# A change to a kernel

A Trainium2 kernel in Tile. Each change is traced through the code before it is run; then its result is given, and at the end why.

## The inputs

From the reference program:

~~~python
kernel_name = 'mk_conv_preact_d4_conv_nhwc128_a823c6'
~~~

The reference program's inputs, by name, type and shape:

~~~text
x: float32 [4, 56, 56, 128]
L0_conv_wq: float32 [128, 128]
L0_conv_bq: float32 [128]
L0_conv_wk: float32 [128, 128]
L0_conv_bk: float32 [128]
L0_conv_wv: float32 [128, 128]
L0_conv_bv: float32 [128]
L0_conv_wo: float32 [128, 128]
L0_conv_bo: float32 [128]
L0_conv_w1: float32 [128, 512]
L0_conv_b1: float32 [512]
L0_conv_w2: float32 [512, 128]
L0_conv_b2: float32 [128]
L0_conv_g1: float32 [128]
L0_conv_be1: float32 [128]
L0_conv_g2: float32 [128]
L0_conv_be2: float32 [128]
L1_conv_w_in: float32 [128, 512]
L1_conv_conv_w: float32 [3, 3, 1, 256]
L1_conv_conv_b: float32 [256]
L1_conv_w_xproj: float32 [256, 40]
L1_conv_w_dt: float32 [8, 256]
L1_conv_b_dt: float32 [256]
L1_conv_A_log: float32 [256, 16]
L1_conv_D_param: float32 [256]
L1_conv_ln_w: float32 [256]
L1_conv_ln_b: float32 [256]
L1_conv_w_out: float32 [256, 128]
L2_conv_kernel: float32 [3, 3, 128, 128]
L2_conv_bias: float32 [128]
L2_conv_offset_w: float32 [3, 3, 128, 18]
L2_conv_offset_b: float32 [18]
L3_conv_wq: float32 [128, 128]
L3_conv_bq: float32 [128]
L3_conv_wk: float32 [128, 128]
L3_conv_bk: float32 [128]
L3_conv_wv: float32 [128, 128]
L3_conv_bv: float32 [128]
L3_conv_wo: float32 [128, 128]
L3_conv_bo: float32 [128]
L3_conv_w1: float32 [128, 512]
L3_conv_b1: float32 [512]
L3_conv_w2: float32 [512, 128]
L3_conv_b2: float32 [128]
L3_conv_g1: float32 [128]
L3_conv_be1: float32 [128]
L3_conv_g2: float32 [128]
L3_conv_be2: float32 [128]
~~~

## The kernel

This version passes the check below. Parts that the changes do not touch are left out, as marked.

~~~python
import math
from contextlib import ExitStack
import numpy as np
import concourse.bass as bass
import concourse.tile as tile
from concourse import mybir
from concourse._compat import with_exitstack
F32 = mybir.dt.float32
F32R = mybir.dt.float32r
I32 = mybir.dt.int32
AF = mybir.ActivationFunctionType
ALU = mybir.AluOpType
AX = mybir.AxisListType
PSUM = bass.MemoryType.PSUM
DRAM = bass.MemoryType.DRAM
P = 128
HW = 56
# ... lines 18 to 21 left out
DK = P // NH
SCALE = 1.0 / math.sqrt(DK)
WS = 7
# ... lines 25 to 60 left out
    at, n = {}, 0
    for name, w in cols:
        at[name] = (n, w)
        n += w
    return at, n
class _Net:
# ... lines 67 to 93 left out
        self.xs = [wp.tile([P, L], F32, tag=f"x{i}", name=f"x{i}") for i in range(2)]
# ... lines 95 to 97 left out
        at, n = _offsets(COLS[layer])
# ... lines 99 to 156 left out
    def swin_prepare(self, layer):
        nc, w = self.nc, self.w[layer]
        boe = self.keep.tile([P, 1], F32, tag=f"boe_{layer}", name=f"boe_{layer}")
        with self.tc.tile_pool(name=f"prep_{layer}", bufs=1, space=PSUM) as ps:
            p = ps.tile([P, 512], F32, tag="mm", name="prep")
# ... lines 162 to 164 left out
    def window_pieces(self, wi):
        r0 = wi * WS + SHIFT
        cut = min(WS, HW - r0)
        rows = [(0, cut, r0)] + ([(cut, WS, 0)] if cut < WS else [])
        cc = HW - ((NWIN - 1) * WS + SHIFT)
        cols = [(0, NWIN - 1, 0, WS, SHIFT), (NWIN - 1, NWIN, 0, cc, HW - cc), (NWIN - 1, NWIN, cc, WS, 0)]
        for ra, rb, y in rows:
# ... lines 172 to 176 left out
    def windows(self, layer, x, x1, gn, sb, bank):
# ... lines 178 to 205 left out
        def keys(t):
            pk = later.pop(("k", t))[:, :BAND].rearrange("p (w k) -> p w k", k=n1)
            for h in range(NH):
                rows = slice(h * DK, (h + 1) * DK)
                nc.scalar.activation(kb[t % 2][rows, :, h, :], pk[rows], AF.Identity, bias=w["bk"][rows])
# ... lines 211 to 232 left out
        def normalize(t):
# ... lines 234 to 236 left out
            for j in range(2):
                rows = slice(64 * j, 64 * j + 64)
                nc.gpsimd.tensor_tensor(pz[t % 2][rows, :, j, :n1], s[rows], d[rows, :, None].to_broadcast([64, ng, n1]), ALU.mult)
# ... lines 240 to 248 left out
        def weigh(t):
            at, v = later.pop(("at", t)), later.pop(("v", t))
            po = bank("pwo")
            for r in range(NPR):
                for h in range(NH):
                    rows = slice(h * DK, (h + 1) * DK)
                    nc.tensor.matmul(po[rows, r * P : (r + 1) * P], lhsT=v[:, r * P + h * DK : r * P + (h + 1) * DK], rhs=at[:, r, h * P : (h + 1) * P], start=True, stop=True)
# ... lines 256 to 264 left out
    def attention(self, layer, b, x1, oT, sb):
# ... lines 266 to 284 left out
        with tc.manual_schedule():
# ... lines 286 to 297 left out
            def maxima_out(i, bank, tb):
# ... lines 299 to 301 left out
                ng = tb.tile([P, 2, NH], F32, tag="ng", name="ng")
                nc.vector.tensor_reduce(ng[:, :nb], mx[:, i : i + nb], AX.X, ALU.max, negate=True)
                yield
                n4 = tb.tile([P, 2, P], F32, tag="n4", name="n4")
# ... lines 306 to 313 left out
                hi = tb.tile([P, 2 * P], F32R, tag="hi", name="hi")
# ... lines 315 to 317 left out
            with tc.tile_pool(name="ap_sb", bufs=2) as tb, tc.tile_pool(name="ap_ps", bufs=8, space=PSUM) as ps:
                bank = lambda name: ps.tile([P, 512], F32, tag="mm", name=name)
                of_windows = self.windows(layer, x, x1, self.group_norm(b, tb, bank), tb, bank)
                self.table_of_both()
                ln = {}
                def center(c):
                    (pc,) = self.ln_center([x1[:, part((c + 3) % NCK)]], bank)
                    sq = tb.tile([P, 2, CH], F32, tag="ln_sq", name="ln_sq")
# ... lines 326 to 398 left out
                rows = [maxima_out(i, bank, tb) for i in (0, 2)]
                for _ in range(3):
                    for r in rows:
                        next(r)
            with tc.tile_pool(name="at_sb", bufs=2) as tb, tc.tile_pool(name="at_ps", bufs=2, space=PSUM) as ps:
                bank = lambda name: ps.tile([P, 512], F32, tag="mm", name=name, bufs=7)
# ... lines 405 to 407 left out
                def maxima(h, short):
# ... lines 409 to 421 left out
                    while undone and all(not t or t[0][0] >= undone[0] + size[undone[0]] for t in todo):
                        outs.append(maxima_out(undone.pop(0), bank, tb))
# ... lines 424 to 440 left out
                def score(g, h):
# ... lines 442 to 445 left out
                    if (g, p) not in es:
                        es[g, p] = tb.tile([P, 2, CH], F32, tag="e", name="e", bufs=12)
                    nc.tensor.matmul(t[:, :CH], lhsT=ks[head(h), k * KB : (k + 1) * KB], rhs=qs[head(h), part(qc)], start=False, stop=True)
                    nc.scalar.activation(es[g, p][:nk, j, :], t[:nk, :CH], AF.Exp, scale=SCALE)
                def summed(g, p):
                    qc, k = divmod(g, NKB)
                    nk = min(KB, L - k * KB)
                    if k == 0:
                        if qc not in sums:
                            sums[qc] = tb.tile([P, NH, CH], F32, tag="es", name="es")
# ... lines 456 to 461 left out
                def values(g):
# ... lines 463 to 470 left out
                    if k in by_ones(qc):
                        pd = bank("pd")
                        ones(nk, src, pd)
                        if k == by_ones(qc)[0]:
                            m["rest"] = tb.tile([P, CH], F32, tag="rest", name="rest")
# ... lines 476 to 480 left out
                    if k == NKB - 1:
                        m["ou"] = tb.tile([P, CH], F32, tag="ou", name="ou", bufs=1)
# ... lines 483 to 497 left out
                for g in range(ng + 8):
# ... lines 499 to 504 left out
                    first = (2 * p, 2 * p + 1)
# ... lines 506 to 508 left out
                    if g < ng:
                        maxima(early_max, True)
                        maxima(late_max, False)
                        for h in first:
                            shifted(g, h)
                        for h in first:
                            score(g, h)
                        summed(g, p)
                    if g < ng:
# ... lines 518 to 520 left out
                        maxima(first[0], False)
                        score(g, late_max)
                        maxima(first[1], False)
# ... lines 524 to 532 left out
    def swin_attention(self, layer, b, s1):
# ... lines 534 to 536 left out
        with self.tc.tile_pool(name="sw2", bufs=1) as s2:
# ... lines 538 to 549 left out
    def mlp(self, layer, b, x1, oT, last, alone):
        nc, tc, w, x = self.nc, self.tc, self.w[layer], self.x_of(b)
        with tc.tile_pool(name="mlp", bufs=2) as sb, tc.tile_pool(name="mlp_ps", bufs=1, space=PSUM) as ps:
            bank = lambda name, tag="mm": ps.tile([P, 512], F32, tag=tag, name=name, bufs={"mm": 6 if alone else 2, "pc": 2 if alone else 1}[tag])
# ... lines 554 to 587 left out
                    nc.tensor.matmul(m["py", n][:, :CH], lhsT=w["w2"][:, f * P : (f + 1) * P], rhs=h[:, f, :], start=(f == 0), stop=(f == 3))
            def store(n):
                del m["h", n]
                nc.vector.scalar_tensor_tensor(x[:, cols(n)], m.pop(("py", n))[:, :CH], w["b2"], x2[:, cols(n)], ALU.add, ALU.add)
# ... lines 592 to 641 left out
    def mamba_conv(self, b, s1, made, alone):
# ... lines 643 to 645 left out
        with tc.tile_pool(name="mc", bufs=2, reuse_waits="tile") as sb, tc.tile_pool(name="mc_ps", bufs=1, space=PSUM) as ps:
            bank = lambda name, tag="mm": ps.tile([P, 512], F32, tag=tag, name=name, bufs={"mm": 6 if alone else 2, "pc": 2 if alone else 1}[tag])
# ... lines 648 to 654 left out
            def diagonals():
                for i in range(KK):
                    nc.vector.tensor_scalar_mul(dg[:, i, :], self.ident, w["conv_w"][:, i : i + 1])
# ... lines 658 to 688 left out
            def rows(c):
                m["px", c] = bank("px")
                for j in range(2):
                    nc.tensor.matmul(m["px", c][:NX, :CH], lhsT=w["w_xproj"][:, j * NX : (j + 1) * NX], rhs=xa[:, j, part(c)], start=(j == 0), stop=(j == 1))
            def rows_out(c):
                m["xd", c] = sb.tile([NX, CH], F32, tag="xd", name="xd", bufs=3)
# ... lines 695 to 726 left out
                    f(c, *args)
                    return True
            def both(c, ks):
                taps(c, ks)
                conv(c, ks)
            normed(0)
            normed(1)
            for c in range(2):
                inputs(c)
                inputs_out(c)
                yield 1.8
            diagonals()
            normed(2)
            for c in range(NCK + 3):
                if do(delta, c - 2):
                    yield 1.7
                do(silu, c - 1)
                do(delta_out, c - 2)
                do(normed, c + 3)
                do(one_more, c - 3)
                if do(inputs, c + 2):
                    yield 1.8
                do(inputs_out, c + 2)
                if do(both, c, range(0, 3)):
                    yield 2.6
                if do(rows, c - 1):
                    yield 1.7
                do(rows_out, c - 1)
                if do(both, c, range(3, 6)):
                    yield 2.6
                do(logarithm, c - 3)
                do(exponential, c - 2)
                if do(both, c, range(6, KK)):
                    yield 2.6
                do(step_sizes, c - 3)
    def direction(self, t, d, r, n):
        a = t.rearrange("p j (h w) -> p j h w", w=HW)
        if d % 2 == 1:
            a = a.rearrange("p j h w -> p j w h")
        if d < 2:
            return a[:, :, r : r + n, :]
        return a[:, :, HW - r - n : HW - r, :][:, :, ::-1, ::-1]
    def mamba_scan(self, b, xa, ya, s1):
        nc, tc, w = self.nc, self.tc, self.w["L1"]
        A = self.A.rearrange("p (j n) -> p j n", n=NST)
        dmask, halves = self.w["C"]["dmask"][:TK, :], self.w["C"]["halves"][:YR, :]
        with tc.tile_pool(name="ms", bufs=2, reuse_waits="tile") as sb, tc.tile_pool(name="ms_ps", bufs=2, space=PSUM, reuse_waits="tile") as ps, tc.manual_schedule():
            carry = sb.tile([P, 2, 4, NST, 2], F32, tag="carry", name="carry", bufs=1)
            nc.vector.memset(carry, 0.0)
            das = [sb.tile([P, 2, NST, RW], F32, tag=f"da{i}", name=f"da{i}", bufs=1) for i in range(3)]
            for da in das:
                nc.gpsimd.memset(da[:, :, :, 0:2], 0.0)
            x2 = sb.tile([64 + NX, SC], F32R, tag="x2", name="x2", bufs=1)
            nc.gpsimd.memset(x2.bitcast(F32), 0.0)
            made, plan, soon = {}, {}, {}
            def at(t, f, plan=plan):
                plan.setdefault(t, []).append(f)
            def bank(name):
                return ps.tile([P, 512], F32, tag="mm", name=name)
            def chunk(c):
                m = made["c", c] = {}
                first = 32 * c
                def load():
                    m["xd"] = sb.tile([NX, SC], F32, tag="xd", name="xd", bufs=1)
                    nc.sync.dma_start(m["xd"], self.xd_d[b][:, c * SC : (c + 1) * SC])
                    m["dl"] = sb.tile([P, 2, SC], F32, tag="dl", name="dl")
                    nc.sync.dma_start(m["dl"], self.dl_d[b][:, :, c * SC : (c + 1) * SC])
                def split(k):
                    return k.rearrange("k (s t) -> k s t", t=TB)
                def high():
                    m["xs"] = sb.tile([NX, SC // TB, 4, TB], F32, tag="xs", name="xs", bufs=1)
                    m["xh"] = sb.tile([NX, SC], F32R, tag="xh", name="xh", bufs=1)
                    nc.scalar.copy(m["xh"], m["xd"])
                    for g in (0, 2):
                        nc.scalar.copy(m["xs"][:, :, g, :], split(m["xh"].bitcast(F32)))
                def low():
                    nc.gpsimd.tensor_tensor(m["xs"][:, :, 1, :], split(m["xd"]), split(m["xh"].bitcast(F32)), ALU.subtract)
                def low2():
                    nc.scalar.copy(m["xs"][:, :, 3, :], m["xs"][:, :, 1, :])
                def both():
                    nc.scalar.copy(x2[:NX], m["xd"])
                    nc.scalar.copy(split(x2[64 : 64 + NX]), m["xs"][:, :, 1, :])
                at(first - 32, load)
                at(first - 22, high)
                at(first - 20, low)
                at(first - 18, low2)
                at(first - 14, both)
            def rows(s):
                m = made["r", s] = {}
                first = 16 * s
                src = made["c", s // 2]
                where = (s % 2) * 2 * HW
                def b_rows(r):
                    m["pb"] = bank("pbt")
                    for tb in range(2):
                        nc.tensor.transpose(
                            m["pb"][:TK, tb * NX : (tb + 1) * NX], src["xs"][:, (s % 2) * 4 + 2 * r + tb].rearrange("k g t -> k (g t)"), self.ident[:NX, :NX]
                        )
                def b_diag(r, tb):
                    t = m[r, tb] = sb.tile([TK, NST, TB], F32R, tag="dgb", name="dgb", bufs=6)
                    nc.vector.tensor_tensor(
                        t,
                        m["pb"][:TK, tb * NX + DTR : tb * NX + DTR + NST][:, :, None].to_broadcast([TK, NST, TB]),
                        dmask[:, None, :].to_broadcast([TK, NST, TB]),
                        ALU.mult,
                    )
                def c_spread(k):
                    if k == 0:
                        m["cb"] = sb.tile([P, NST, 2 * HW], F32, tag="cb", name="cb")
                    m["pc", k] = bank("pcb")
                    for i in range(4):
                        r = DTR + NST + 4 * k + i
                        nc.tensor.matmul(
                            m["pc", k][:, i * 2 * HW : (i + 1) * 2 * HW], lhsT=self.ident2[:, r : r + 1].to_broadcast([64 + NX, P]), rhs=x2[:, where : where + 2 * HW],
                            start=True, stop=True,
# ... lines 842 to 855 stand in the diff
                first = 8 * g - 15
                src = made["c", s // 2]
                dl = lambda: src["dl"][:, j, (s % 2) * 2 * HW : (s % 2 + 1) * 2 * HW].rearrange("p (r t) -> p r t", t=HW)
                flat = lambda t: t.rearrange("p d s g t -> p (d s) g t")
                def mult(d):
                    if d == 0:
                        made["du", s] = sb.tile([P, 2, 4, 2 * HW], F32, tag="du", name="du", bufs=1)
                    rows = src["dl"][:, :, (s % 2) * 2 * HW : (s % 2 + 1) * 2 * HW].rearrange("p j (r t) -> p j r t", t=HW)
                    nc.gpsimd.tensor_tensor(made["du", s][:, :, d, :].rearrange("p j (r t) -> p j r t", t=HW), rows, self.direction(xa, d, 2 * s, 2), ALU.mult)
                def decays(n):
                    m["da"] = das[g % 3]
                    for n in (n, n + 1):
                        nc.scalar.activation(m["da"][:, :, n, 2:], dl(), AF.Exp, scale=A[:, j, n : n + 1])
                def high():
                    m["dh"] = sb.tile([P, 4, 4, 4, TB], F32R, tag="dh", name="dh", bufs=1)
                    du = made["du", s][:, j].rearrange("p d (s t) -> p (d s) t", t=TB)
                    nc.scalar.copy(flat(m["dh"])[:, :, 0:2, :], du[:, :, None, :].to_broadcast([P, 16, 2, TB]))
                def low():
                    du = made["du", s][:, j].rearrange("p d (s t) -> p (d s) t", t=TB)
                    nc.gpsimd.tensor_tensor(flat(m["dh"])[:, :, 2, :], du, flat(m["dh"])[:, :, 0, :].bitcast(F32), ALU.subtract)
                def low2():
                    nc.scalar.copy(flat(m["dh"])[:, :, 3, :], flat(m["dh"])[:, :, 2, :].bitcast(F32))
                def turn(i):
                    m["pt", i] = bank("pt")
                    for d in range(4):
                        nc.tensor.transpose(m["pt", i][:TK, d * P : (d + 1) * P], m["dh"][:, d, i].bitcast(F32).rearrange("p g t -> p (g t)"), self.ident)
                def keep(i):
                    m["ut", i] = sb.tile([TK, 4, P], F32R, tag="ut", name="ut", bufs=6)
                    nc.scalar.copy(m["ut", i].rearrange("k d c -> k (d c)"), m.pop(("pt", i))[:TK, :])
                for d in range(4 * (1 - j)):
                    at(first - 2 + 2 * d, lambda d=d: mult(d))
                for i in range(8):
                    at(first + 5 + i, lambda i=i: decays(2 * i), soon)
                at(first + 5, high)
                at(first + 6, low)
                at(first + 8, low2)
                for i in range(4):
                    at(first + 10 + i, lambda i=i: keep(i))
                    at(first + 9 + i, lambda i=i: turn(i))
            units = [(g, r, d) for g in range(HW) for r in range(2) for d in range(4)]
            nu = len(units)
            banks, pairs, sums, backs = {}, {}, {}, {}
            def inputs(u):
                g, r, d = units[u]
                pu = ps.tile([P, 1024], F32, tag="dbu", name="dbu")
                pu = pu[:, 512 - UW // 2 : 512 + UW // 2].rearrange("p (n t) -> p n t", n=NST)
                for tb in range(2):
                    for h in range(2):
                        nc.tensor.matmul(
                            pu[:, 8 * h : 8 * h + 8, 2 + tb * TB : 2 + (tb + 1) * TB],
                            lhsT=made[g]["ut", 2 * r + tb][:, d, :],
                            rhs=made["r", g // 2][r, tb][:, 8 * h : 8 * h + 8, :].rearrange("k n t -> k (n t)"),
                            start=True,
                            stop=True,
                        )
                banks[u] = pu
            def inject(u):
                g, r, d = units[u]
                nc.scalar.copy(banks[u][:, :, 0:2], carry[:, g % 2, d])
            def scan(u):
                g, r, d = units[u]
                if d % 2 == 0:
                    pairs[u // 2] = sb.tile([P, 2, NST, RW], F32, tag="hs", name="hs", bufs=3)
                flat = lambda t: t.rearrange("p n t -> p (n t)")
                nc.vector.tensor_tensor_scan(flat(pairs[u // 2][:, d % 2]), flat(made[g]["da"][:, r]), flat(banks.pop(u)), 0.0, ALU.mult, ALU.add)
            def save(u):
                g, r, d = units[u]
                nc.scalar.copy(carry[:, g % 2, d], pairs[u // 2][:, d % 2, :, HW:])
            def weigh(u):
                g, r, d = units[u]
                hs = pairs[u // 2][:, d % 2, :, 2:]
                nc.gpsimd.tensor_tensor(hs, hs, made["r", g // 2]["cb"][:, :, r * HW : (r + 1) * HW], ALU.mult)
            def add_up(u):
                q, e = divmod(u, 2)
                if e == 0:
                    sums[q] = ps.tile([P, 512], F32, tag="yt", name="yt")
                hs = pairs[q][:, e].rearrange("p (n m) t -> p n (m t)", m=2)
                for n in range(NST // 2):
                    nc.tensor.matmul(
                        sums[q][:YR, e * P : (e + 1) * P], lhsT=hs[:, n, :], rhs=self.ident,
                        start=(n == 0), stop=(n == NST // 2 - 1), is_transpose=True,
                    )
                if e == 1:
                    pairs.pop(q)
            def sum_out(q):
                backs[q] = sb.tile([YR, 2, P], F32, tag="ys", name="ys", bufs=9)
                nc.scalar.copy(backs[q].rearrange("r e c -> r (e c)"), sums.pop(q)[:YR, : 2 * P])
            def back(s, e):
                pb = made["pb", s, e] = bank("pyb")
                for d in range(2):
                    for j in range(2):
                        for r in range(2):
                            t, n = backs[4 * (2 * s + j) + 2 * r + e], (2 * d + j) * 2 + r
                            nc.tensor.matmul(pb[:, n * HW : (n + 1) * HW], lhsT=t[:, d, :], rhs=halves, start=True, stop=True)
            def back_add(s, d):
                pb = made["pb", s, d // 2][:, 4 * HW * (d % 2) : 4 * HW * (d % 2 + 1)].rearrange("p (j r t) -> p j r t", j=2, t=HW)
                yv = self.direction(ya, d, 2 * s, 2)
                nc.vector.tensor_tensor(yv, yv, pb, ALU.add)
# ... lines 954 to 962 stand in the diff
                        at(t, lambda s=s, d=d: back(s, d // 2))
                    at(t + 1 + d % 2, lambda s=s, d=d: back_add(s, d))
            for u in range(-32, nu + 9):
                if 0 <= u - 1 < nu:
                    save(u - 1)
                if 0 <= u + 1 < nu:
                    inputs(u + 1)
                for f in soon.pop(u, ()):
                    f()
                if 0 <= u - 1 < nu:
                    weigh(u - 1)
                if 0 <= u < nu:
                    scan(u)
                    if u + 1 < nu:
                        inject(u + 1)
                elif u == -1:
                    inject(0)
                if 0 <= u - 3 < nu:
                    add_up(u - 3)
                if 0 <= u - 4 < nu and u % 2 == 1:
                    sum_out((u - 5) // 2)
                for f in plan.pop(u, ()):
                    f()
            assert not plan and not soon
    def mamba_out(self, b, ya, gn):
        nc, tc, w, x = self.nc, self.tc, self.w["L1"], self.x_of(b)
        with tc.tile_pool(name="mo", bufs=2) as sb, tc.tile_pool(name="mo_ps", bufs=8, space=PSUM) as ps, tc.manual_schedule():
            bank = lambda name: ps.tile([P, 512], F32, tag="mm", name=name)
            part = lambda c: slice(c * CH, (c + 1) * CH)
            m = {}
            def mean(c):
                pm = m["pm", c] = bank("pm")
                for j in range(2):
                    nc.tensor.matmul(pm[:, :CH], lhsT=self.center[2][1], rhs=ya[:, j, part(c)], start=(j == 0), stop=(j == 1))
            def less(c):
                pm = m.pop(("pm", c))
                xc = m["xc", c] = sb.tile([P, 2, CH], F32, tag="xc", name="xc", bufs=4)
                sq = m["sq", c] = sb.tile([P, 2, CH], F32, tag="sq", name="sq")
                for j in range(2):
                    nc.vector.tensor_add(xc[:, j, :], pm[:, :CH], ya[:, j, part(c)])
                for j in range(2):
                    nc.scalar.activation(sq[:, j, :], xc[:, j, :], AF.Square)
            def tokens(c):
                m["xg", c] = sb.tile([P, CH], F32, tag="xg", name="xg2")
                self.gn_apply(m["xg", c], x[:, part(c)], gn)
            def gate(c):
                xg = m.pop(("xg", c))
                z = m["z", c] = sb.tile([P, 2, CH], F32, tag="z", name="z", bufs=3)
                for j in range(2):
                    pz = bank("pz")
                    nc.tensor.matmul(pz[:, :CH], lhsT=w["w_in"][:, (2 + j) * P : (3 + j) * P], rhs=xg, start=True, stop=True)
                    nc.scalar.activation(z[:, j, :], pz[:, :CH], AF.Silu)
            def spread(c):
                sq, pv = m.pop(("sq", c)), bank("ln_pv")
                for j in range(2):
                    nc.tensor.matmul(pv[:, :CH], lhsT=self.all1, rhs=sq[:, j, :], start=(j == 0), stop=(j == 1))
                rs = m["rs", c] = sb.tile([P, CH], F32, tag="rs", name="rs")
                self.table_of_both()
                self.one_over_root(rs, pv[:, :CH], 0.5 / P)
            def scale(c):
                xc, rs = m["xc", c], m.pop(("rs", c))
                nc.vector.tensor_mul(xc, xc, rs[:, None, :].to_broadcast([P, 2, CH]))
                for j in range(2):
                    nc.scalar.activation(xc[:, j, :], xc[:, j, :], AF.Identity, bias=w["ln_b"][:, j : j + 1], scale=w["ln_w"][:, j : j + 1])
            def gated(c):
                xc = m["xc", c]
                nc.vector.tensor_mul(xc, xc, m.pop(("z", c)))
            def out(c):
                xc = m.pop(("xc", c))
                po = m["po", c] = bank("pmo")
                for j in range(2):
                    nc.tensor.matmul(po[:, :CH], lhsT=w["w_out"][:, j * P : (j + 1) * P], rhs=xc[:, j, :], start=(j == 0), stop=(j == 1))
            def store(c):
                nc.vector.tensor_add(x[:, part(c)], x[:, part(c)], m.pop(("po", c))[:, :CH])
                self.stats(b, c)
            def do(f, c):
                if 0 <= c < NCK:
                    f(c)
            tokens(0)
            for c in range(-1, NCK + 1):
# ... lines 1043 to 1051 left out
    def deform_prepare(self):
        nc, tc = self.nc, self.tc
        self.tables = [self.dpool.tile([TR * TR + 1, 2 * P], F32, tag=f"tab{b}", name=f"tab{b}") for b in range(self.B)]
        with tc.tile_pool(name="zeros", bufs=1, side="right") as sb:
# ... lines 1056 to 1062 left out
    def deform(self, b):
# ... lines 1064 to 1068 left out
        tiles = -(-L // P)
# ... lines 1070 to 1072 left out
        with tc.tile_pool(name="df", bufs=1, side="right") as s1, tc.tile_pool(name="df_ps", bufs=1, space=PSUM, side="right") as s1x:
# ... lines 1074 to 1090 left out
            with tc.tile_pool(name="dc", bufs=1, side="right") as sb, tc.tile_pool(name="dc_ps", bufs=3, space=PSUM, side="right") as ps:
                bank = lambda name: ps.tile([P, 512], F32, tag="mm", name=name)
# ... lines 1093 to 1115 left out
                of = sb.tile([P, 2, CH], F32, tag="of", name="of")
# ... lines 1117 to 1120 left out
                for g in range(2):
                    n = min(4, NCK - 4 * g)
                    rows = slice(32 * g, min(HW, 32 * g + 32))
                    nc.vector.tensor_copy(gp[:, 1 + rows.start : 1 + rows.stop, 1 : 1 + HW], gv[:, rows, :])
                base = w["base"]
                for g in range(2):
# ... lines 1127 to 1159 left out
                    both = lambda t: t[:, 2 * ns.start : 2 * ns.stop]
                    nc.vector.tensor_scalar(both(pos), both(pos), -1.0, float(HW), ALU.max, ALU.min)
                    nc.vector.tensor_copy(both(fi), both(pos))
                    nc.vector.tensor_copy(both(fl), both(fi))
                    nc.vector.tensor_tensor(both(up), both(fl), both(pos), ALU.is_gt)
                    nc.vector.tensor_sub(both(fl), both(fl), both(up))
                    fl2 = both(fl).rearrange("q (n s) -> q n s", s=2)
# ... lines 1167 to 1171 left out
                    nc.vector.tensor_sub(both(fr[:, 1, :]), both(pos), both(fl))
                    nc.vector.tensor_scalar(both(fr[:, 0, :]), both(fr[:, 1, :]), -1.0, 1.0, ALU.mult, ALU.add)
# ... lines 1174 to 1178 left out
            with tc.tile_pool(name="dg", bufs=2, side="right") as sb, tc.tile_pool(name="dg_ps", bufs=1, space=PSUM, side="right") as ps:
# ... lines 1180 to 1209 left out
                    nc.tensor.matmul(made[c][:, :m], lhsT=w["kernel"][:, n * P : (n + 1) * P], rhs=turned[c, j][:, k, :m], start=(n == 0), stop=(n == KK - 1))
# ... lines 1211 to 1321 left out
        at, n = _offsets(cols)
# ... lines 1323 to 1345 left out
~~~

## The check

Each version is built for the chip and then run in the instruction-level simulator with its race detector on. The run must end, and the outputs must be finite and agree with the reference within bounds. A version can fail by a data race, a semaphore race, a deadlock, NaN or inf, wrong values, a read of memory that it has not written, or a refusal by the build. The simulator fills memory that was never written with NaN and refuses most reads of bytes that still belong to an earlier tile. Tile gives a tile its slot at its first write; tiles of one tag take their slots in the order in which the code first writes them, while other ready work may be reordered; a deadlock over slots is found when the kernel is built. The race detector takes semaphore waits and drains, with what follows from them, as order. Queue order serves between TensorE's matmuls and transposes, except in the row-tile case below; on another engine it does not order a compute instruction's write after an earlier compute instruction's read, whatever the distance. It also counts as data races, when nothing orders them, two engines on one PSUM bank and 32-partition quadrant, reads included; two matmuls from different row tiles of one tiling mode into one bank and quadrant; and two Pool instructions in which different Q7 cores both read or both write the same 16 partitions, the cores being counted from each operand's start partition. A wait on an engine's compute instruction covers its earlier compute instructions. Most reads of SBUF or PSUM bytes last written under another tensor's name are refused, padding included.

## Change 1, to the kernel above

~~~diff
--- before.py
+++ after.py
@@ -842,14 +842,16 @@
                         )
                 def c_out(k):
                     nc.scalar.copy(m["cb"][:, 4 * k : 4 * k + 4, :].rearrange("p n t -> p (n t)"), m.pop(("pc", k))[:, : 8 * HW])
-                for r in range(2):
-                    t = first - 16 + 9 * r
-                    at(t, lambda r=r: b_rows(r))
-                    for tb in range(2):
-                        at(t + 1 + tb, lambda r=r, tb=tb: b_diag(r, tb))
+                def diagonals():
+                    for r in range(2):
+                        t = first - 7 + 5 * r
+                        at(t, lambda r=r: b_rows(r))
+                        for tb in range(2):
+                            at(t + 1 + tb, lambda r=r, tb=tb: b_diag(r, tb))
                 for k, t in enumerate((-10, -9, -2, -1)):
                     at(first + t + 1, lambda k=k: c_out(k))
                     at(first + t, lambda k=k: c_spread(k))
+                return diagonals
             def inputs_of(g):
                 s, j = divmod(g, 2)
                 m = made[g] = {}
@@ -954,9 +956,10 @@
             for s in range(HW // 2):
                 if s % 2 == 0:
                     chunk(s // 2)
-                rows(s)
+                diagonals = rows(s)
                 for g in (2 * s, 2 * s + 1):
                     inputs_of(g)
+                diagonals()
                 for d in range(4):
                     t = 16 * s + 19 + 3 * (d // 2)
                     if d % 2 == 0:
~~~

### Trace

1. The diff, in order.
 - `rows(s)`: the loop that scheduled `b_rows` and `b_diag` at once becomes a closure `diagonals()`. Base times move from `first - 16 + 9 * r` (offsets -16 and -7) to `first - 7 + 5 * r` (offsets -7 and -2). Touched: PSUM tag `mm` (`pbt`), SBUF tag `dgb` (6 slots), and reads of `xs` (tag `xs`, 1 slot).
 - `rows` now returns `diagonals`; `c_out` and `c_spread` keep their times.
 - The driver calls `diagonals()` after both `inputs_of(g)` calls, so within one plan step these entries follow the `keep` and `turn` entries.

2. New times with `first = 16 * s`. `b_rows(0)` is at 16s-7, and `b_diag(0, 0..1)` at 16s-6 and 16s-5. `b_rows(1)` is at 16s-2, and `b_diag(1, 0..1)` at 16s-1 and 16s. The earliest is -7 for s=0, inside `range(-32, nu + 9)`. The closure captures this call's `first`, `m` and `b_rows`, and it is called before the next `rows`, so no late binding goes wrong.

3. Are the diagonals ready for `inputs`? `inputs(u + 1)` is emitted at step u. Unit 16s (r=0) is emitted at step 16s-1, after 16s-5. Unit 16s+4 (r=1) is emitted at 16s+3, after 16s. Both keys `made["r", g // 2][r, tb]` exist and are written by then, so this closes.

4. Do the six `dgb` slots suffice? Each s makes four tiles, in order (0,0), (0,1), (1,0), (1,1). The tile (0,0) of s+1 takes the slot of (1,0) of s-1, whose last reader is unit 16s-1, emitted at 16s-2. The new write comes at 16s+10. The tile (1,0) of s+1, written at 16s+15, takes the slot of (0,0) of s. The last reader there is unit 16s+11, emitted at 16s+10. Both readers precede the writers in code, so the slots turn over.

5. Is `m["pb"]` overwritten too early? `b_rows(1)` rebinds it at 16s-2, while `b_diag(0, 1)` used it at 16s-5. The name belongs to `made["r", s]`, and `made["pb", s, e]` is another key. Closed.

6. PSUM tag `mm` has two slots.
 - Around 16s-7 the sequence is `pbt`, then `pt` at 16s-6, then `pt` at 16s-5. That third bank may take the slot of `pbt`, whose last reader `b_diag(0, 1)` stands later in the same step, but on VectorE.
 - VectorE reaches that reader after `scan(16s-5)`, which needs `inputs`, `inject` and `decays` emitted earlier. TensorE waits and then goes on; no cycle arises from this slot.
 - At 16s-2 the order is `pcb`, `keep(3)`, `pbt`; at 16s-1 `c_out(2)` releases the first before `c_spread(3)` asks for a slot. This closes as well.

7. Who writes the source of the moved read? `b_rows` transposes `src["xs"][:, (s % 2) * 4 + 2 * r + tb]`, with `src = made["c", s // 2]`. Each chunk makes a fresh tile: `m["xs"] = sb.tile(..., tag="xs", name="xs", bufs=1)` in `high`, at `first - 22` with `first = 32 * c`. The groups are filled by `high` (two copies), `low` at 32c-20 and `low2` at 32c-18.
 - Even s=2c reads at 32c-7 and 32c-2, after all writes of its chunk.
 - Odd s=2c+1 reads at 32c+9 (r=0) and 32c+14 (r=1).
 - `high` of chunk c+1 runs at 32(c+1)-22 = 32c+10.
 Before the change the odd reads stood at 32c and 32c+9, the last one step ahead of that `high`. Now the second stands four steps behind it.

8. First trip with numbers: s=1, c=0. `chunk(1)` schedules `high` at step 10. `rows(1)` has `first = 16`, so `b_rows(1)` runs at step 14 and reads chunk 0's `xs`, indices 6 and 7. Tag `xs` has one slot. At step 10 the copy `nc.scalar.copy(m["xs"][:, :, g, :], ...)` is the first write of chunk 1's tile. It must wait until chunk 0's tile is released, and that release depends on all its accessors, including the TensorE transposes of step 14.

9. Could ScalarE simply wait until TensorE reaches step 14? The block runs under `tc.manual_schedule()`, and the Trainium skill's PSUM page states that the ScalarE queue is strict FIFO and that matmuls start and complete in program order.
 - Behind the blocked copy, ScalarE holds `save(10)` and `inject(12)`, both emitted at step 11.
 - `scan(12)` on VectorE reads the bank that `inject(12)` fills, so it cannot run.
 - At step 13 TensorE must issue `inputs(14)`. Tag `dbu` has two slots, so unit 14 takes the bank pair of unit 12, which is released only by `scan(12)`.
 - `inputs(14)` stands before step 14's plan entries, so the transposes of `b_rows(1)` never start.
 The cycle is: `high` (chunk 1) → `b_rows(1)` of s=1 → `inputs(14)` → `scan(12)` → `inject(12)` → `high`.

10. Could it appear as a read of another tile's bytes instead? Chunk 1's tile gets its slot only at its first write, after the release, and the release counts the late read. The write is therefore held rather than let through. The same crossing repeats at s=3 (step 46 against 42) and so on to s=25; s=27 has no following chunk.

11. Is `x2` also crossed? `both` of chunk c+1 is at 32c+18, and the last `c_spread` of s=2c+1 is at 32c+15. Those times are unchanged, so that place stays in order.

12. Weighing. The diagonals, their slots and the PSUM banks hold. The single-slot `xs` tile is asked for again at step 10 while its old reader stands at step 14, behind work that needs ScalarE to move. This cycle is certain on the written order, and the forecast is a deadlock over slots, to be found at the build.

Verdict before the run: it deadlocks (chance of passing: 4 in 100).

### Result

The version deadlocked.

~~~text
DeadlockException: Deadlock detected!
Tile xd_9777 (needed by I-9778, InstDMACopy from kernel.py::791) is waiting for a slot of tag 'xd' (without tag= or offset=, a tile's tag is its name) of pool 'ms' (bufs=1); all of that tag's slots are held by xd_8875.
Tile xs_9127 (needed by I-9130, InstTensorCopy from kernel.py::801) is waiting for a slot of tag 'xs' (without tag= or offset=, a tile's tag is its name) of pool 'ms' (bufs=1); all of that tag's slots are held by xs_8749.
Tile pt_9185 (needed by I-9186, InstMatmult from kernel.py::883) is waiting for a slot of tag 'mm' of pool 'ms_ps' (bufs=2); all of that tag's slots are held by pt_9120, pt_9156.
If the tiles on a line above must be live at the same time, raise bufs= for their tag or give some of them another tag.
  line 1344, in kernel: with tile.TileContext(nc) as tc:
~~~

## Trying a fix

Steps 8-10 found this: `xs_9127` is chunk 1's tile in `high` at step 10, `xs_8749` chunk 0's. Step 9's stall comes earlier: `pt_9185`, `turn(2)` at 12, needs `keep(0)` behind `high`. `xd_9777` follows. Refill must pass step 14; moving it needs no space.

~~~diff
--- before.py
+++ after.py
@@ -808,7 +808,7 @@
                     nc.scalar.copy(split(x2[64 : 64 + NX]), m["xs"][:, :, 1, :])
                 at(first - 32, load)
-                at(first - 22, high)
-                at(first - 20, low)
-                at(first - 18, low2)
+                at(first - 17, high)
+                at(first - 15, low)
+                at(first - 13, low2)
                 at(first - 14, both)
             def rows(s):
~~~

`high` of chunk c+1 now stands at 32c+15, behind the last transpose of chunk c at 32c+14. `low` at 32c+17 still precedes `both` at 32c+18, and `low2` at 32c+19 precedes the first transpose at 32c+25. `both` and `x2` keep their times, and no memory is added. The main risk is a second deadlock in the two `mm` banks at steps 14 and 15, but each earlier bank's reader precedes its successor there. Chance of passing: 90 in 100.

The patched version passed the check.

The run confirms that refilling `xs` at 32c+15 removes the cycle and that the `mm` banks at steps 14 and 15 hold; the patched version was not run on a chip. It cures the fault for the check and keeps the later diagonals. It gives up lead: `low` precedes `both` by one step instead of six. A second `xs` slot was the other place, but whether space allows it rests on left-out lines.

## Why change 1 failed

The deciding rule is that a tag with `bufs=1` holds one live tile, so the first write of the next tile waits for every use of the last one, and no such use may need that write or, under `tc.manual_schedule()`, work queued behind it on its engine, directly or through other engines. The rule comes from `bufs=1` on `xs`, Tile's slot release and the engine order that `tc.manual_schedule()` fixes. Before the change, the last `b_rows` read at 32c+9 came one step ahead of `high` at 32c+10.

On a chip. The build stops while the instructions are being ordered, so no program exists and nothing reaches a chip.

The trace in hindsight. The cause was right, decided by step 8. One leg of the cycle in step 9 was not the one that stopped the build: "At step 13 TensorE must issue `inputs(14)`" with tag `dbu`. TensorE stops earlier, at step 12, and the message lists `mm` and no `dbu`. Step 9 named only `save(10)` and `inject(12)` behind the copy and omitted `keep(0)`, emitted at step 11. Recounted, the deciding steps 7, 8 and 10 hold. The result bears out step 10: the write was held, and there was no read of foreign bytes. In the patched version `low2` comes after `both`, which is harmless, because of `xs` `both` reads only the group that `low` writes.

To carry over. When reads of a `bufs=1` tile are moved later in a hand-written schedule, compare the last read with the first write of that tag's next tile for every user of the tile, here the odd s, and check whether that last read needs, directly or through other engines, work that stands behind the waiting write on its engine.
